# A change to a kernel

A Trainium2 kernel in raw Bass. Each change is traced through the code before it is run; then its result is given, and at the end why.

## The inputs

From the reference program:

~~~python
kernel_name = 'mk_sandwich_d2_jaxref_r8_55eb37'
~~~

The reference program's inputs, by name, type and shape:

~~~text
L0_attn_x: float32 [2, 1024, 256]
L0_attn_wq: float32 [256, 256]
L0_attn_wk: float32 [256, 64]
L0_attn_wv: float32 [256, 64]
L0_attn_wo: float32 [256, 256]
L0_ffn_W_fc: float32 [1024, 256]
L0_ffn_W_proj: float32 [256, 1024]
L1_attn_W_in: float32 [256, 1216]
L1_attn_W_out: float32 [512, 256]
L1_attn_dt_bias: float32 [64]
L1_attn_A_log: float32 [64]
L1_attn_D_param: float32 [64]
L1_attn_B_bias: float32 [64, 64]
L1_attn_C_bias: float32 [64, 64]
L1_attn_rope_freqs: float32 [64, 32]
L1_attn_norm_w: float32 [512]
L1_ffn_factors: float32 [8, 256, 256]
L1_ffn_bias: float32 [256]
~~~

## The kernel

This version passes the check below. Parts that the changes do not touch are left out, as marked.

~~~python
from contextlib import ExitStack
import numpy as np
import concourse.bass as bass
from concourse import mybir
F32 = mybir.dt.float32
BF16 = mybir.dt.bfloat16
ALU = mybir.AluOpType
ACT = mybir.ActivationFunctionType
AX = mybir.AxisListType.X
P = 128
BLOCKS = 4
ARENA = 43392
C = 256
KC = C // P
EPS_LN = 1e-5
H0, G0, D0, WIN = 16, 4, 16, 32
HPG = H0 // G0
SPLIT = 6 * D0
# ... lines 19 to 24 stand in the diff
HEADS, HD, NS = 64, 8, 64
DI = HEADS * HD
ROT = NS // 2
EPS_SS = 1e-6
Q = 64
# ... lines 30 to 36 stand in the diff
        n = i + 1
        if n <= 4:
            nh = 4 // n
# ... lines 40 to 77 left out
        self.region, self.used = region, 0
    def take(self, *shape, dt=F32, parts=P):
        n = int(np.prod(shape))
        words = n if dt == F32 else (n + 1) // 2
        flat = self.region[0:parts, self.used:self.used + words]
        self.used += words
        if dt != F32:
            flat = flat.bitcast(dt)
        assert self.used <= self.region.shape[1], self.used
        if len(shape) == 1:
            return flat
        names = "abcdef"[:len(shape)]
        return flat.rearrange(f"p ({' '.join(names)}) -> p {' '.join(names)}", **dict(zip(names, shape)))
def build(nc, x, wq, wk, wv, wo, w_fc, w_proj, w_in, w_out, dt_bias, a_log, d_param, b_bias, c_bias, freqs, norm_w,
          factors, bias, ident_d, cos_d, sin_d, masks_d, reset_d, pick_d, spread_d, steps_d, heads_d, out):
    NB, T, _ = x.shape
    NT = T // P
# ... lines 95 to 98 left out
    with ctx:
        def sb(name, shape, dt=F32):
            return ctx.enter_context(nc.sbuf_tensor(name, shape, dt))
        def sem(name):
            return ctx.enter_context(nc.semaphore(name))
        PS = ctx.enter_context(nc.psum_tensor("PS", [P, 8, 512], F32))
        def psb(bank, n=1):
            return PS[:, bank, :].bitcast(BF16)
        ident = sb("ident", [P, P])
# ... lines 108 to 115 left out
        w_in_s = sb("w_in_s", [P, KC, 2 * DI + 3 * NS])
# ... lines 117 to 120 left out
        dtb = sb("dtb", [P, HEADS])
        dpar = sb("dpar", [P, HEADS])
        rate = sb("rate", [P, 1])
# ... lines 124 to 126 left out
        X = sb("X", [P, NT, C])
        S = sb("S", [P, NT, C])
        XN = S
        XT = sb("XT", [P, KC, T])
        bst = sb("bst", [P, NT, 6])
        mv = sb("mv", [P, NT, 2])
        var = sb("var", [P, 2 * NT])
        power = sb("power", [P, 2 * NT])
        rstd = sb("rstd", [P, 2 * NT])
# ... lines 136 to 140 left out
        arena = Arena(region)
# ... lines 142 to 173 left out
        arena = Arena(region)
# ... lines 175 to 183 left out
        onesc = sbl("onesc", [P, 1])
        touch = sbl("touch", [P, 1])
        gs = sbl("gs", [P, NT])
        arena = Arena(region)
        arena.used = spare_at
# ... lines 189 to 193 left out
        arena.used = attention_used
        XF = arena.take(NT, C)
        arena.used = attention_used
        TW = arena.take(2, 2048)
# ... lines 198 to 203 left out
        ternary_used = arena.used
        setup_used = attention_used + 4096
        arena = Arena(region)
        XS = arena.take(NT, DI)
        XV = arena.take(4, T)
        XW = arena.take(NT, DI)
        ELT = arena.take(NT, HEADS)
        CD = arena.take(PAIRS, T // Q)
# ... lines 212 to 231 stand in the diff
        arena.used = shared
        T1 = arena.take(2, T)
        T2 = arena.take(2, T)
        PB1 = arena.take(2, T)
        PB2 = arena.take(T)
        PC1 = arena.take(2, T)
        PC2 = arena.take(T)
        BT = arena.take(2, NT, P)
        DD = arena.take(2, T)
# ... lines 241 to 244 left out
        arena.used = max(arena.used, setup_used, prep_used)
# ... lines 246 to 249 left out
        NL = arena.take(HEADS, Q, dt=BF16)
# ... lines 251 to 258 left out
        arena.used = small_at
# ... lines 260 to 267 left out
        arena.used = shared
# ... lines 269 to 272 left out
        sources_d = nc.dram_tensor("sources_scratch", (HEADS, 3, T), BF16, kind="Internal").ap()
        turns_d = nc.dram_tensor("turns_scratch", (PAIRS, 3, 8, P), BF16, kind="Internal").ap()
        s_w = sem("weights_loaded")
# ... lines 276 to 280 left out
        s_rt = sem("root_ready")
# ... lines 282 to 337 left out
        s_inc = sem("in_proj_copied")
        s_ab = sem("dt_abs_ready")
        s_lg = sem("dt_log_ready")
        s_bd = sem("bc_dup_ready")
        s_bdt = sem("bc_dup_transposed")
        s_xv = sem("bc_rows_ready")
        s_dt = sem("dt_ready")
        s_dtt = sem("dt_transposed")
        s_dtc = sem("dt_t_ready")
        s_ix = sem("x_projected")
        s_xc = sem("x_projection_copied")
        s_rst = sem("reset_loaded")
# ... lines 350 to 355 stand in the diff
        s_lc = sem("chunk_decays_masked")
        s_eh = sem("decay_exps_ready")
        s_tk = sem("decays_transposed")
        s_tkc = sem("decays_by_token_ready")
# ... lines 360 to 366 left out
        s_nl = sem("decay_weights_loaded")
        s_mv0 = sem("first_rows_loaded")
        s_mv = sem("rows_loaded")
        s_prep = sem("token_factors_ready")
        s_zm = sem("phases_ready")
        s_nz = sem("negative_turn_weights_ready")
        s_t1 = sem("sines_ready")
# ... lines 374 to 403 left out
        NLOAD = 13
# ... lines 405 to 409 left out
        def rooted(b, name):
            return b * len(ROOTS) + ROOTS.index(name) + 1
        @block.sync
        def _(sp):
# ... lines 414 to 422 left out
            ):
                sp.dma_start(dst, src, allow_slow_non_contiguous=True).then_inc(s_first, 16)
# ... lines 425 to 435 left out
            ):
                sp.dma_start(dst, src, allow_slow_non_contiguous=True).then_inc(s_w, 16)
# ... lines 438 to 453 left out
            for b in range(NB):
# ... lines 455 to 475 left out
                sp.dma_start(RST, reset_d).then_inc(s_rst, 16)
                sp.wait_ge(s_lp, b + 1)
                sp.dma_start(parts_d[:, 0:3, :], LP).then_inc(s_lps, 16)
                sp.wait_ge(s_lps, (b + 1) * 16)
# ... lines 480 to 502 stand in the diff
                        if not (last and k >= 2):
                            swap(it * 4 + k + 2, k)
# ... lines 505 to 520 left out
        def _(pool):
# ... lines 522 to 525 left out
            def loop_constants():
                pool.wait_ge(s_qxt, NT)
                pool.wait_ge(s_w, 16 * NLOAD)
# ... lines 529 to 614 left out
            def root(b, name, dst, lo=0, hi=NT):
                pool.wait_ge(s_va, rooted(b, name))
                nc.gpsimd.tensor_tensor(dst[:, lo:hi], var[:, lo:hi], power[:, lo:hi], ALU.pow).then_inc(s_rt, 1)
# ... lines 618 to 627 left out
            for b in range(NB):
                root(b, "att", rstd)
                for i in range(NT):
# ... lines 631 to 638 left out
                    ):
                        src = part[:, r, H0:20, :].unsqueeze(2)
# ... lines 641 to 651 left out
                root(b, "ff_b", rstd, NT - 2, NT)
                for half in range(2):
                    for k in range(1, HK):
                        pool.wait_ge(s_hq, b * 16 + half * HK + k + 1)
                        nc.gpsimd.tensor_tensor(HQ[:, 0], HQ[:, 0], HQ[:, k], ALU.add)
                        pool.drain()
                    pool.drain().then_inc(s_hs, 1)
                for half in range(2):
                    g = slice(4 * half, 4 * half + 4)
# ... lines 661 to 675 stand in the diff
                        pool.wait_ge(s_pm, at(b, n))
                        nc.gpsimd.tensor_tensor(PB1[:, r], PB1[:, r], PB2, ALU.add).then_inc(s_bb, 1)
                slots(0)
# ... lines 679 to 681 left out
                if b + 1 < NB:
                    pool.wait_ge(s_yd, (b + 1) * PAIRS)
# ... lines 684 to 688 left out
        def _(act):
# ... lines 690 to 697 left out
            nc.scalar.mul(nident[:], ident[:], -1.0).then_inc(s_wb, 1)
            weights = [w1T.rearrange("p k h -> p (k h)"), w2T.rearrange("p k c -> p (k c)")]
            def late_constants(n):
                act.wait_ge(s_wtp, n + 1)
                src = PS[:, MAX_BANKS[n % 3], :]
                if n == 0:
                    nc.scalar.copy(rows[:], src[:, 0:4 * PAIRS].rearrange("p (k r) -> p k r", k=4)).then_inc(s_wtc, 1)
# ... lines 705 to 707 left out
                    nc.scalar.copy(heads, heads_f.rearrange("p (k c) -> p k c", k=4)).then_inc(s_kc, 1)
                    act.drain()
                    act.wait_ge(s_fz, 13 * 16)
                else:
# ... lines 712 to 714 left out
                    nc.scalar.copy(weights[u // 4][:, (u % 4) * 512:(u % 4 + 1) * 512], src).then_inc(s_wtc, 1)
# ... lines 716 to 719 left out
            for b in range(NB):
                transposed_input(b, 0)
                act.wait_ge(s_one, b + 1)
                for i in range(NT + 2):
# ... lines 724 to 732 left out
                    if 0 < i <= NT:
# ... lines 734 to 738 left out
                        nc.scalar.copy(dst, SP1[:, n % 2, 0:H0, :].unsqueeze(2).to_broadcast(list(dst.shape))).then_inc(s_qxq, 1)
# ... lines 740 to 751 left out
                for step in plan:
                    kind, i = step[:2]
                    if kind == "score":
                        act.wait_ge(s_st, b * nunits + u + 1)
                        act.wait_ge(s_pv, b * nunits + max(u - 2 * G0 + 1, 0))
                        nc.scalar.activation(PB[:, u % (2 * G0), :], PS[:, 2 + u % 2, :], ACT.Exp).then_inc(s_p, 1)
# ... lines 758 to 760 left out
                    elif kind == "local2":
                        act.wait_ge(s_slu, b * NT + i + 1)
                        nc.scalar.activation(PLE[:], PL[:], ACT.Exp).then_inc(s_ple, 1)
                    elif kind == "local3":
                        act.wait_ge(s_ol, b * NT + i + 1)
                        act.wait_ge(s_ot, b * NT + max(i - 1, 0))
                        nc.scalar.copy(OL2[:, i % 2, :], PS[:, 7, :]).then_inc(s_olc, 1)
                    elif kind == "rows":
                        act.wait_ge(s_mst, b * NT + i + 1)
                        act.wait_ge(s_mr, (b * NT + i) * 48)
                        nc.scalar.copy(MS[:], psb(7)[0:3 * H0, 0:P]).then_inc(s_ms, 1)
                    elif kind == "flush":
                        act.wait_ge(s_pv, b * nunits + sum(s[0] == "score" and s[1] <= i for s in plan))
                        act.wait_ge(s_ot, b * NT + i)
                        nc.scalar.copy(OG[:], PS[:, 4, :]).then_inc(s_og, 1)
# ... lines 776 to 778 left out
                    elif kind == "out3":
                        act.wait_ge(s_wo, b * NT + i + 1)
                        nc.scalar.copy(S[:, i, :], PS[:, 7, 0:C]).then_inc(s_s, 1)
                if b == 0:
                    nc.scalar.activation(rate[64:128], alog[64:128], ACT.Exp)
                    act.drain()
                    nc.scalar.mul(rate[64:128], rate[64:128], -1.0).then_inc(s_na, 1)
                transposed_input(b, 1, 0, 4)
                for half in range(2):
# ... lines 788 to 803 left out
                    for c in range(KC):
                        act.wait_ge(s_yf, b * 4 + half * 2 + c + 1)
                        act.wait_ge(s_y, b * 4 + half * 2)
                        nc.scalar.copy(YF[:, c], PS[:, 5 + c, :]).then_inc(s_yfc, 1)
                    act.wait_ge(s_wts, 32 * half)
                    for j in range(2):
# ... lines 810 to 847 stand in the diff
                    nc.scalar.activation(T1[:, k % 2], PS[:, 0:2, :].rearrange("p k t -> p (k t)"), ACT.Sin,
                                         scale=-6.283185).then_inc(s_t1, 1)
                def spread_decays(n, k):
                    act.wait_ge(s_ss, at(b, n, 2))
                    nc.scalar.copy(DEC[:, k % 2, :, 1:16],
                                   CD[:, bass.ds(n, 1), 0:15].to_broadcast([P, 16, 15])).then_inc(s_d0, 1)
# ... lines 854 to 858 left out
                def decays(n, k):
                    act.wait_ge(s_dp, at(b, n))
                    act.wait_ge(s_mt, at(b, n, 2))
                    nc.scalar.activation(DD[:, k % 2], PS[:, 0:2, :].rearrange("p k t -> p (k t)"),
                                         ACT.Exp).then_inc(s_de, 1)
                def out_copy(n, k):
                    act.wait_ge(s_yt, at(b, n))
                    act.wait_ge(s_yi, at(b, n, 2))
                    nc.scalar.copy(YC[:, k % 2], PS[:, 6, :]).then_inc(s_yc, 1)
# ... lines 868 to 881 left out
                def slots(it, first, last):
                    for k in range(4):
                        n = it * 4 + k
                        spread_decays(n, k)
                        if not (last and k >= 2):
                            sines(n + 2, k)
                        turn_copy(n, k, 0)
                        if not (first and k == 0):
                            out_copy(n - 1, k + 3)
                        decays(n, k)
# ... lines 892 to 899 stand in the diff
                with act.Fori(1, LAST) as it:
                    slots(it, False, False)
                slots(LAST, False, True)
                out_copy(PAIRS - 1, 1)
                for i in range(NT + 2):
# ... lines 905 to 908 left out
                    if 0 < i <= NT:
# ... lines 910 to 912 left out
                        nc.scalar.activation(GQ, XS[:, n, :], ACT.Square, accum_out=gs[:, n:n + 1]).then_inc(s_sq, 1)
                        act.wait_ge(s_gt, b * NT + n + 1)
                        act.wait_ge(s_so, b * NT + max(n - 1, 0))
                        nc.scalar.copy(GT[:, n % 2], PS[:, 2 + n % 2, :].rearrange("p (k t) -> p k t", k=4)).then_inc(s_gtc, 1)
                    if i > 1:
                        n = i - 2
                        act.wait_ge(s_so, b * NT + n + 1)
                        nc.scalar.copy(S[:, n, :], PS[:, 4 + n % 2, 0:C]).then_inc(s_s, 1)
                transposed_input(b, 3)
        @block.vector
        def _(dve):
# ... lines 924 to 932 left out
            def root():
                dve.drain().then_inc(s_va, 1)
# ... lines 935 to 945 left out
            def normalized(b, name, X=X, lo=0, hi=NT):
                dve.wait_ge(s_rt, rooted(b, name))
                for i in range(lo, hi):
                    nc.vector.tensor_scalar(XN[:, i, :], X[:, i, :], mv[:, i, 0:1], rstd[:, i:i + 1], ALU.subtract,
                                            ALU.mult).then_inc(s_xn, 1)
            def added(b, name, block, lo, hi, rms=False):
                w = slice(lo, hi)
                dve.wait_ge(s_rt, rooted(b, name))
# ... lines 954 to 967 left out
            for b in range(NB):
# ... lines 969 to 973 left out
                for i in range(NT):
# ... lines 975 to 980 left out
                    bc = lambda t, a, e: t[:, i, a:e].unsqueeze(1).to_broadcast([P, 20, e - a])
# ... lines 982 to 996 left out
                for step in plan:
                    kind, i = step[:2]
                    if kind == "max":
                        _, _, h, nh, k0, nk = step
                        dve.wait_ge(s_sm, b * npieces + p + 1)
                        src = PS[:, MAX_BANKS[p % 3], 0:nh * nk * P].rearrange("p (h k) -> p h k", h=nh)
                        nc.vector.reduce_max(MB[:, h:h + nh, k0 // 4], src, AX).then_inc(s_smu, 1)
                        p += 1
                    elif kind == "local1":
# ... lines 1006 to 1009 left out
                        nc.vector.tensor_tensor(PL[:].rearrange("p (h k) -> p h k", h=H0), sl,
                                                ML[:].unsqueeze(2).to_broadcast([P, H0, WIN]), ALU.subtract).then_inc(s_slu, 1)
# ... lines 1012 to 1015 left out
                    elif kind == "split":
# ... lines 1017 to 1029 left out
                        nc.vector.tensor_tensor(MX[:, 2, :], NR[:], MX[:, 1, :], ALU.subtract).then_inc(s_mx, 1)
                        dve.drain()
                    elif kind == "out1":
                        if b == 0 and i == NT - 1:
                            dve.wait_ge(s_w, 16 * NLOAD)
# ... lines 1035 to 1048 left out
                        nc.vector.tensor_tensor(AG2[:], AG[:], AL[:], ALU.add).then_inc(s_at, 1)
# ... lines 1050 to 1053 left out
                for u in range(2 * HK):
                    if b == 0 and u == HK:
                        dve.wait_ge(s_fac, 32)
                        nc.vector.tensor_reduce(fsum[:], fac.rearrange("p k r e -> p k e r"), AX, ALU.add).then_inc(s_fs, 1)
# ... lines 1058 to 1063 stand in the diff
                    nc.vector.tensor_scalar(var[:, lo:hi], PS[:, 4, lo:hi], 1.0 / HID, EPS_FF, ALU.mult, ALU.add)
                    root()
                    moments(S, lo, hi, b * BLOCKS * NT + NT)
                    dve.wait_ge(s_rt, rooted(b, f"ffq_{half}"))
                    scaled_variance(lo, hi)
# ... lines 1069 to 1120 stand in the diff
                    dve.wait_ge(s_bb, at(b, n, 1))
                    dve.wait_ge(s_bc, at(b, n, 1))
                    dve.wait_ge(s_yt, at(b, n, 2))
                    g = lambda j: rows[:, j, bass.ds(n, 1)]
                    nc.vector.scalar_tensor_tensor(PB1[:, k % 2], XV[:, 0], g(0), T1[:, k % 2], ALU.add, ALU.mult)
                    nc.vector.scalar_tensor_tensor(PB2, XV[:, 1], g(1), T2[:, k % 2], ALU.add, ALU.mult)
                    nc.vector.scalar_tensor_tensor(PC1[:, k % 2], XV[:, 2], g(2), T1[:, k % 2], ALU.add, ALU.mult)
                    nc.vector.scalar_tensor_tensor(PC2, XV[:, 3], g(3), T2[:, k % 2], ALU.add, ALU.mult).then_inc(s_pm, 1)
                def rotated_c(n, k):
                    dve.wait_ge(s_pm, at(b, n))
                    nc.vector.tensor_tensor(PC1[:, k % 2], PC1[:, k % 2], PC2, ALU.add).then_inc(s_bc, 1)
                def mixing(n, k):
# ... lines 1133 to 1135 left out
                    nc.vector.tensor_tensor(MT[:, k % 2].rearrange("p (k t) -> p k t", k=2), PS[:, 2:4, :],
                                            DD[:, k % 2].rearrange("p (k t) -> p k t", k=2), ALU.mult).then_inc(s_mt, 1)
                    dve.wait_ge(s_zc, at(b, n))
                    dve.wait_ge(s_d0, at(b, n))
                    nc.vector.tensor_tensor_scan(SS[:, k % 2].rearrange("p e k -> p (e k)"),
                                                 DEC[:, k % 2].rearrange("p e k -> p (e k)"),
                                                 PS[:, 5, 15:271], 0.0, ALU.mult, ALU.add).then_inc(s_ss, 1)
                def pair_outputs(n):
                    dve.wait_ge(s_yi, at(b, n + 1))
                    e = ELT[:, :, bass.ds(n * 2, 4)].unsqueeze(3).to_broadcast([P, NT, 4, HD])
                    y = PS[:, 7, :].rearrange("p (y t e d) -> p y t e d", y=2, t=NT, d=HD)
                    own = XS[:, :, bass.ds(n * 16, 32)].rearrange("p t (e d) -> p t e d", d=HD)
                    d = dpar[:, bass.ds(n * 2, 4)].unsqueeze(1).unsqueeze(3).to_broadcast([P, NT, 4, HD])
                    nc.vector.tensor_tensor(YT, y[:, 0], e, ALU.mult)
                    nc.vector.tensor_tensor(own, own, d, ALU.mult)
                    dve.drain()
                    nc.vector.tensor_tensor(YT, YT, y[:, 1], ALU.add)
                    dve.drain()
                    nc.vector.tensor_tensor(own, own, YT, ALU.add).then_inc(s_yd, 2)
# ... lines 1155 to 1162 stand in the diff
                            pair_outputs(n - 3)
                slots(0, True, False)
                with dve.Fori(1, LAST) as it:
                    slots(it, False, False)
                slots(LAST, False, True)
                mixing(PAIRS - 1, 3)
                pair_outputs(PAIRS - 2)
                def gate(i):
                    dve.wait_ge(s_sz, b * NT + i + 1)
                    nc.vector.tensor_tensor(XS[:, i, :], XS[:, i, :], SZ[:, i % 2], ALU.mult).then_inc(s_gg, 1)
# ... lines 1173 to 1176 left out
                def rank_out(lo, hi):
                    for i in range(lo, hi):
                        dve.wait_ge(s_f, b * NT + i + 1)
                        nc.vector.scalar_tensor_tensor(S[:, i, :], PS[:, i % 4, 0:C], RANK ** -0.5, bias_s[:],
                                                       ALU.mult, ALU.add).then_inc(s_s, 1)
# ... lines 1182 to 1197 left out
                dve.wait_ge(s_rt, rooted(b, "gq_0"))
# ... lines 1199 to 1206 left out
                dve.wait_ge(s_rt, rooted(b, "gq_1"))
# ... lines 1208 to 1222 left out
        def _(pe):
            mm = nc.tensor.matmul
            tr = nc.tensor.transpose
            pe.wait_ge(s_first, 16 * NFIRST)
            pe.wait_ge(s_wb, 1)
            def late_constants(n):
# ... lines 1229 to 1239 left out
                for q in range(4):
                    if u < 4:
                        k, h = u // 2, (u % 2) * 4 + q
                        src = TW[:, 0, h * C + k * P:h * C + (k + 1) * P]
                    else:
                        h, k = (u - 4) * 2 + q // 2, q % 2
                        src = TW[:, 1, k * HID + h * P:k * HID + (h + 1) * P]
                    last = tr(PS[:, MAX_BANKS[n % 3], q * P:(q + 1) * P], src, ident[:])
                last.then_inc(s_wtp, 1)
            def transpose_input(b, block, lo=0, hi=NT):
                for i in range(lo, hi):
                    if block in (1, 2) and i == 1:
                        pe.wait_ge(s_s, b * BLOCKS * NT + block * NT)
                    pe.wait_ge(s_xn, b * BLOCKS * NT + block * NT + i + 1)
                    pe.wait_ge(s_xt, b * BLOCKS * NT + block * NT + max(i - 1, 0))
                    for k in range(KC):
                        last = tr(PS[:, 6 + i % 2, k * P:(k + 1) * P], XN[:, i, k * P:(k + 1) * P], ident[:])
                    last.then_inc(s_xtp, 1)
            def transposed(b, block, hi=NT):
                pe.wait_ge(s_xt, b * BLOCKS * NT + block * NT + hi)
            for b in range(NB):
                transpose_input(b, 0)
                transposed(b, 0)
                for i in range(NT + 2):
# ... lines 1264 to 1278 left out
                    if i >= 2:
                        n = i - 2
                        pe.wait_ge(s_w, 16 * NLOAD)
# ... lines 1282 to 1300 left out
                for step in plan:
# ... lines 1302 to 1326 left out
                    elif kind == "local3":
                        pe.wait_ge(s_w, 16 * NLOAD)
# ... lines 1329 to 1340 left out
                    elif kind == "rows":
                        pe.wait_ge(s_w, 16 * NLOAD)
# ... lines 1343 to 1393 left out
                for half in range(2):
# ... lines 1395 to 1413 left out
                    if half == 1:
                        pe.wait_ge(s_va, rooted(b, "ffq_0"))
# ... lines 1416 to 1419 left out
                    for j in range(2):
                        for i in range(2):
                            for c in range(KC):
                                last = tr(PS[:, (7, 5)[j], i * C + c * P:i * C + (c + 1) * P],
                                          YF[:, c, (2 * j + i) * P:(2 * j + i + 1) * P], ident[:])
                        last.then_inc(s_y, 1)
                def project_steps(i):
                    pe.wait_ge(s_inc, b * NT + max(i - 1, 0))
                    for c in range(KC):
                        last = mm(PS[:, 2 + i % 2, 0:3 * NS], XT[:, c, i * P:(i + 1) * P], w_in_s[:, c, 2 * DI:],
                                  start=c == 0, stop=c == KC - 1)
                    last.then_inc(s_in, 1)
                def project_x(i):
# ... lines 1433 to 1461 stand in the diff
                        for q in range(4):
                            last = mm(PS[32 * q:32 * q + 32, 6 + i % 2, k * P:(k + 1) * P], v,
# ... lines 1464 to 1479 stand in the diff
                    pe.wait_ge(s_de, at(b, n, 3))
                    for half in range(2):
                        z, turns = PS[:, half, :], flat(MV[0:96, bass.ds(it, 1), half * 512:(half + 1) * 512])
                        mm(z, flat(FZ[0:96, bass.ds(n, 1), :]), turns, start=True, stop=False)
                        mm(z, whole[:, 0], ones_r, start=False, stop=False)
                        mm(z, whole[:, 1], ones_r, start=False, stop=False)
                        last = mm(z, flat(NFZ[0:96, bass.ds(n, 1), :]), turns, start=False, stop=True)
                    last.then_inc(s_zm, 1)
                def decay_args(it, k, ahead):
                    n = it * 4 + k
                    if ahead:
                        pe.wait_ge(s_t1, at(b, n + 2))
# ... lines 1492 to 1506 left out
                def gram(n, k, half):
                    r = k % 2
                    if half == 0:
                        pe.wait_ge(s_w, 16 * NLOAD)
# ... lines 1511 to 1564 left out
                def slots(it, first, last_):
                    for k in range(4):
                        n = it * 4 + k
                        if not (first and k == 0):
                            outputs(n - 1, k + 3)
                        turn(n, k, 0)
                        decay_args(it, k, not (last_ and k >= 2))
                        gram(n, k, 0)
# ... lines 1573 to 1579 stand in the diff
                        elif not last_:
                            phases(it + 1, k - 1)
                        if not (first and k == 0):
                            turn_outputs(n - 1, k + 3)
                pe.wait_ge(s_nz, 1)
                pe.wait_ge(s_fz, 13 * 16)
# ... lines 1586 to 1595 stand in the diff
                    slots(it, False, False)
                slots(LAST, False, True)
                outputs(PAIRS - 1, 3)
                turn_outputs(PAIRS - 1, 3)
                pe.wait_ge(s_yd, (b + 1) * PAIRS)
# ... lines 1601 to 1630 left out
def constants(T):
# ... lines 1632 to 1643 left out
    return dict(
        ident=np.eye(P, dtype=np.float32), cos=by_tile(cos), sin=by_tile(sin), masks=masks,
# ... lines 1646 to 1678 left out
~~~

## The check

Each version is built for the chip and then run in the instruction-level simulator with its race detector on. The run must end, and the outputs must be finite and agree with the reference within bounds. A version can fail by a data race, a semaphore race, a deadlock, NaN or inf, wrong values, a read of memory that it has not written, or a refusal by the build. The simulator fills memory that was never written with NaN and refuses most reads of bytes that still belong to an earlier tile.

## Change 1, to the kernel above

~~~diff
--- before.py
+++ after.py
@@ -19,6 +19,7 @@
 NEG = -1e30
 QX_BANKS = ((0, 1, 2), (3, 6, 7))
 MAX_BANKS = (0, 1, 5)
+X_BANKS = (0, 1, 2, 3, 2, 3, 2, 3)
 EPS_FF = float(np.finfo(np.float32).eps)
 HID, GROUP = 1024, 64
 HK = HID // P
@@ -30,7 +31,7 @@
 PAIRS = HEADS // 2
 ROUND = 1.5 * 2.0 ** 23
 RANK = 8
-ROOTS = ("att", "att_a", "ff_a", "att_b", "ff_b", "ffq_0", "ffo_0", "ss_0", "ffq_1", "ffo_1", "ss_1", "bc",
+ROOTS = ("att", "att_a", "ff_a", "att_b", "ff_b", "ffq_0", "ffo_0", "ss_0", "ffq_1", "ffo_1", "ss_1", "bc_0", "bc_1",
          "gq_0", "go_0", "rk_0", "gq_1", "go_1", "rk_1", "out_0", "out_1")
 def attention_plan(NT):
     def pieces(i):
@@ -212,20 +213,22 @@
         MV = arena.take(PAIRS // 4, T, dt=BF16)
         shared = arena.used
         BCD = arena.take(NT, 3 * NS)
-        BSQ = arena.take(NT, 2 * NS)
+        DT = arena.take(NT, 2, HEADS)
         DTA = arena.take(NT, HEADS)
         DTE = arena.take(NT, HEADS)
-        WT = DTA
+        arena.used = shared + 4 * T
+        BSQ = arena.take(NT, 2 * NS)
         BN = arena.take(NT, 2 * NS)
-        DT = arena.take(NT, 2, HEADS)
         CUM = arena.take(T)
         LH = arena.take(T)
         LRES = BSQ.rearrange("p t n -> p (t n)")
         LP = arena.take(3, T, dt=BF16)
+        arena.used = shared + 10 * T
         ELH = arena.take(T)
         WH = arena.take(T)
-        LCH = DTE.rearrange("p t h -> p (t h)").rearrange("p (r k) -> p r k", r=PAIRS)
         LQ = arena.take(3, T, dt=BF16)
+        LCH = arena.take(PAIRS, T // Q)
+        WT = arena.take(NT, HEADS)
         RST = LQ.rearrange("p q t -> p (q t)").bitcast(F32)[:, 0:T]
         LN, LS = WH, CUM
         prep_used = arena.used
@@ -350,6 +353,7 @@
         s_lh = sem("decays_ready")
         s_lp = sem("parts_ready")
         s_cum = sem("sums_of_steps_ready")
+        s_sc = sem("decays_scaled")
         s_ln = sem("log_steps_ready")
         s_lq = sem("source_parts_ready")
         s_lqs = sem("source_parts_stored")
@@ -480,23 +484,24 @@
                 sp.wait_ge(s_fz, 13 * 16)
                 cum = parts_d[0:HEADS].rearrange("(i q) a t -> (q a) i t", q=8)
                 low = parts_d[HEADS:].rearrange("(i q) a t -> (q a) i t", q=8)
-                for lo, hi, done in ((0, 1, s_mv0), (1, PAIRS // 4, s_mv)):
+                def load_rows(lo, hi, done):
                     for q in range(3):
                         sp.dma_start(MV[32 * q:32 * q + 32, lo:hi], cum[:, lo:hi]).then_inc(done, 16)
                     sp.dma_start(MV[96:128, lo:hi], low[:, lo:hi]).then_inc(done, 16)
-                sp.wait_ge(s_lq, b + 1)
-                sp.dma_start(sources_d, LQ[64:128]).then_inc(s_lqs, 16)
-                sp.wait_ge(s_lqs, (b + 1) * 16)
-                for a in range(3):
-                    sp.dma_start(NL[64 + 16 * a:80 + 16 * a], sources_d[:, a].rearrange("h (k s) -> k h s", s=Q)
-                                 ).then_inc(s_nl, 16)
                 def swap(n, k):
                     sp.wait_ge(s_t1, at(b, n))
                     for q in range(4):
                         sp.dma_start(T2[32 * q:32 * q + 32, k % 2, :],
                                      T1[32 * (q ^ 1):32 * (q ^ 1) + 32, k % 2, :]).then_inc(s_t2[k % 2], 16)
-                sp.wait_ge(s_prep, b + 1)
+                load_rows(0, 1, s_mv0)
+                sp.wait_ge(s_lq, b + 1)
+                sp.dma_start(sources_d, LQ[64:128]).then_inc(s_lqs, 16)
                 swap(0, 0)
+                sp.wait_ge(s_lqs, (b + 1) * 16)
+                for a in range(3):
+                    sp.dma_start(NL[64 + 16 * a:80 + 16 * a], sources_d[:, a].rearrange("h (k s) -> k h s", s=Q)
+                                 ).then_inc(s_nl, 16)
+                load_rows(1, PAIRS // 4, s_mv)
                 swap(1, 1)
                 def slots(it, last):
                     for k in range(4):
@@ -661,15 +666,8 @@
                     root(b, f"ffq_{half}", rstd, g.start, g.stop)
                     root(b, f"ffo_{half}", coef, g.start, g.stop)
                     root(b, f"ss_{half}", rstd, g.start, g.stop)
-                root(b, "bc", rstd, 0, 2 * NT)
-                pool.wait_ge(s_lp, b + 1)
-                nc.gpsimd.tensor_tensor(LQ[64:128, 0], LS[64:128], onesc[64:128].to_broadcast([HEADS, T]), ALU.mult)
-                pool.drain()
-                nc.gpsimd.tensor_tensor(LS[64:128], LS[64:128], LQ[64:128, 0], ALU.subtract)
-                pool.drain()
-                nc.gpsimd.tensor_copy(LQ[64:128, 1], LS[64:128])
-                pool.drain()
-                nc.gpsimd.tensor_tensor(LQ[64:128, 2], LS[64:128], LQ[64:128, 1], ALU.subtract).then_inc(s_lq, 1)
+                for g in range(2):
+                    root(b, f"bc_{g}", rstd, NT * g, NT * g + NT)
                 def slots(it):
                     for k in range(4):
                         n, r = it * 4 + k, k % 2
@@ -810,38 +808,47 @@
                         act.wait_ge(s_y, b * 4 + half * 2 + j + 1)
                         i = half * 4 + 2 * j
                         nc.scalar.copy(S[:, i:i + 2, :].rearrange("p t c -> p (t c)"), PS[:, (7, 5)[j], :]).then_inc(s_s, 2)
+                def copy_x(i):
+                    act.wait_ge(s_ix, b * NT + i + 1)
+                    nc.scalar.copy(XS[:, i, :], PS[:, X_BANKS[i], :]).then_inc(s_xc, 1)
+                def copy_bc(i):
+                    act.wait_ge(s_bdt, b * NT + i + 1)
+                    nc.scalar.copy(XV[:, :, i * P:(i + 1) * P],
+                                   PS[:, 6 + i % 2, :].rearrange("p (k t) -> p k t", k=4)).then_inc(s_xv, 1)
                 for g in range(2):
+                    w = slice(4 * g, 4 * g + 4)
                     transposed_input(b, 2, 4 * g, 4 * g + 4)
                     for i in range(4 * g, 4 * g + 4):
                         act.wait_ge(s_in, b * NT + i + 1)
                         nc.scalar.copy(BCD[:, i, :], PS[:, 2 + i % 2, 0:3 * NS]).then_inc(s_inc, 1)
-                def copy_x(i):
-                    act.wait_ge(s_ix, b * NT + i + 1)
-                    nc.scalar.copy(XS[:, i, :], PS[:, i % 4, :]).then_inc(s_xc, 1)
-                act.wait_ge(s_ab, b + 1)
-                nc.scalar.activation(DTE, DTA, ACT.Abs)
-                act.drain()
-                nc.scalar.activation(DTE, DTE, ACT.Exp, scale=-1.0)
+                    act.wait_ge(s_ab, 2 * b + g + 1)
+                    nc.scalar.activation(DTE[:, w], DTA[:, w], ACT.Abs)
+                    act.drain()
+                    nc.scalar.activation(DTE[:, w], DTE[:, w], ACT.Exp, scale=-1.0)
+                    if g == 0:
+                        for i in range(2):
+                            copy_x(i)
                 act.drain()
                 nc.scalar.activation(DTE, DTE, ACT.Ln, bias=1.0).then_inc(s_lg, 1)
-                for i in range(3):
+                for i in (2, 3):
                     copy_x(i)
+                copy_x(4)
                 act.wait_ge(s_cum, b + 1)
                 nc.scalar.activation(LN[64:128], PS[64:128, 4:6, :].rearrange("p k t -> p (k t)"), ACT.Ln,
                                      scale=float(NS) ** -0.5).then_inc(s_ln, 1)
-                for i in range(3, NT):
-                    copy_x(i)
+                copy_x(5)
+                for i in range(4):
+                    copy_bc(i)
+                act.wait_ge(s_sc, b + 1)
+                nc.scalar.activation(ELH[64:128], LH[64:128], ACT.Exp)
+                for i in range(4, NT - 1):
+                    copy_bc(i)
                 act.wait_ge(s_lh, b + 1)
-                nc.scalar.activation(ELH[64:128], LH[64:128], ACT.Exp)
                 nc.scalar.activation(WH[64:128], WH[64:128], ACT.Exp).then_inc(s_eh, 1)
-                for i in range(NT):
-                    act.wait_ge(s_bdt, b * NT + i + 1)
-                    nc.scalar.copy(XV[:, :, i * P:(i + 1) * P],
-                                   PS[:, 6 + i % 2, :].rearrange("p (k t) -> p k t", k=4)).then_inc(s_xv, 1)
                 act.wait_ge(s_tk, b + 1)
-                nc.scalar.copy(ELT, PS[:, 1, :].rearrange("p (t h) -> p t h", t=NT))
-                nc.scalar.activation(CD, PS[:, 3, :].rearrange("p (r k) -> p r k", r=PAIRS), ACT.Exp)
-                nc.scalar.copy(WT, PS[:, 2, :].rearrange("p (t h) -> p t h", t=NT)).then_inc(s_tkc, 1)
+                nc.scalar.copy(ELT, PS[:, 4, :].rearrange("p (t h) -> p t h", t=NT))
+                nc.scalar.copy(WT, PS[:, 2, :].rearrange("p (t h) -> p t h", t=NT))
+                nc.scalar.activation(CD, PS[:, 3, :].rearrange("p (r k) -> p r k", r=PAIRS), ACT.Exp).then_inc(s_tkc, 1)
                 def sines(n, k):
                     act.wait_ge(s_zm, at(b, n))
                     act.wait_ge(s_pm, at(b, n, 2))
@@ -892,8 +899,11 @@
                         turn_copy(n, k, 1)
                         if k % 2 == 1 and not (last and k == 3):
                             inputs(n + 1, k + 1)
-                for k in range(2):
-                    sines(k, k)
+                sines(0, 0)
+                copy_bc(NT - 1)
+                for i in (6, 7):
+                    copy_x(i)
+                sines(1, 1)
                 act.wait_ge(s_prep, b + 1)
                 inputs(0, 0)
                 slots(0, True, False)
@@ -1058,6 +1068,33 @@
                     dve.wait_ge(s_rl, b * 16 + u + 1)
                     nc.vector.tensor_tensor(hT[:, u % HK, (u // HK) * 512:(u // HK + 1) * 512], RL[:, u % 2],
                                             RL[:, u % 2], ALU.mult).then_inc(s_hh, 1)
+                def step_inputs(g):
+                    w = slice(4 * g, 4 * g + 4)
+                    dve.wait_ge(s_inc, b * NT + 4 * g + 4)
+                    nc.vector.tensor_tensor(DTA[:, w], BCD[:, w, 2 * NS:], dtb[:].unsqueeze(1).to_broadcast([P, 4, HEADS]),
+                                            ALU.add).then_inc(s_ab, 1)
+                def squares(g):
+                    w = slice(4 * g, 4 * g + 4)
+                    nc.vector.tensor_tensor(BSQ[:, w], BCD[:, w, 0:2 * NS], BCD[:, w, 0:2 * NS], ALU.mult)
+                def bc_mean_square(g):
+                    w, v = slice(4 * g, 4 * g + 4), slice(NT * g, NT * g + NT)
+                    dve.drain()
+                    nc.vector.tensor_reduce(var[:, v], BSQ[:, w].rearrange("p t (w n) -> p (t w) n", w=2), AX, ALU.add)
+                    dve.drain()
+                    nc.vector.tensor_scalar(var[:, v], var[:, v], 1.0 / NS, EPS_SS, ALU.mult, ALU.add)
+                    root()
+                def bc_normalized(g):
+                    w, v = slice(4 * g, 4 * g + 4), slice(NT * g, NT * g + NT)
+                    dve.wait_ge(s_rt, rooted(b, f"bc_{g}"))
+                    nc.vector.tensor_tensor(BN[:, w].rearrange("p t (w n) -> p t w n", w=2),
+                                            BCD[:, w, 0:2 * NS].rearrange("p t (w n) -> p t w n", w=2),
+                                            rstd[:, v].rearrange("p (t w) -> p t w", w=2).unsqueeze(3).to_broadcast([P, 4, 2, NS]),
+                                            ALU.mult).then_inc(s_bd, 1)
+                def steps_twice(g):
+                    w = slice(4 * g, 4 * g + 4)
+                    for c in range(2):
+                        last = nc.vector.scalar_tensor_tensor(DT[:, w, c], DTA[:, w], 1e-30, DTE[:, w], ALU.max, ALU.add)
+                    last.then_inc(s_dt, 1)
                 for half in range(2):
                     lo, hi = 4 * half, 4 * half + 4
                     dve.wait_ge(s_qs, b * 2 + half + 1)
@@ -1069,52 +1106,57 @@
                     added(b, f"ffo_{half}", 1, lo, hi, rms=True)
                     moments(X, lo, hi)
                     variance(lo, hi)
+                    if half == 1:
+                        step_inputs(0)
+                        squares(0)
                     normalized(b, f"ss_{half}", X, lo, hi)
-                dve.wait_ge(s_inc, (b + 1) * NT)
-                nc.vector.tensor_tensor(DTA, BCD[:, :, 2 * NS:], dtb[:].unsqueeze(1).to_broadcast([P, NT, HEADS]),
-                                        ALU.add).then_inc(s_ab, 1)
-                nc.vector.tensor_tensor(BSQ, BCD[:, :, 0:2 * NS], BCD[:, :, 0:2 * NS], ALU.mult)
-                dve.drain()
-                nc.vector.tensor_reduce(var[:, 0:2 * NT], BSQ.rearrange("p t (w n) -> p (t w) n", w=2), AX, ALU.add)
-                dve.drain()
-                nc.vector.tensor_scalar(var[:, 0:2 * NT], var[:, 0:2 * NT], 1.0 / NS, EPS_SS, ALU.mult, ALU.add)
+                bc_mean_square(0)
+                step_inputs(1)
+                squares(1)
+                bc_mean_square(1)
+                bc_normalized(0)
                 dve.wait_ge(s_lg, b + 1)
-                nc.vector.scalar_tensor_tensor(DT[:, :, 0], DTA, 1e-30, DTE, ALU.max, ALU.add)
-                nc.vector.scalar_tensor_tensor(DT[:, :, 1], DTA, 1e-30, DTE, ALU.max, ALU.add).then_inc(s_dt, 1)
-                root()
-                dve.wait_ge(s_rt, rooted(b, "bc"))
+                steps_twice(0)
+                steps_twice(1)
+                bc_normalized(1)
                 dve.wait_ge(s_dtt, b + 1)
                 dve.wait_ge(s_rst, (b + 1) * 16)
                 nc.vector.tensor_tensor_scan(CUM, RST, PS[:, 4:6, :].rearrange("p k t -> p (k t)"), 0.0, ALU.mult, ALU.add).then_inc(s_cum, 1)
                 dve.drain()
-                nc.vector.tensor_scalar(LH, CUM, rate[:], None, ALU.mult)
+                nc.vector.tensor_scalar(LH, CUM, rate[:], None, ALU.mult).then_inc(s_sc, 1)
                 dve.drain()
+                nc.vector.tensor_copy(LP[:, 0], LH)
+                dve.drain()
+                nc.vector.tensor_tensor(LRES, LH, LP[:, 0], ALU.subtract)
+                dve.drain()
+                nc.vector.tensor_copy(LP[:, 1], LRES)
+                dve.drain()
+                nc.vector.tensor_tensor(LP[:, 2], LRES, LP[:, 1], ALU.subtract).then_inc(s_lp, 1)
                 lh, ls = (a[64:128].rearrange("h (k s) -> h k s", s=Q) for a in (LH, LS))
                 dve.wait_ge(s_ln, b + 1)
                 nc.vector.tensor_tensor(LS[64:128], LH[64:128], LN[64:128], ALU.subtract)
                 dve.drain()
                 nc.vector.tensor_tensor(WH[64:128].rearrange("h (k s) -> h k s", s=Q),
                                         lh[:, :, Q - 1:Q].to_broadcast([HEADS, T // Q, Q]), ls, ALU.subtract).then_inc(s_lh, 1)
-                nc.vector.tensor_copy(LP[:, 0], LH)
-                nc.vector.memset(PS[:, 5, :], 0.0)
-                dve.drain()
-                nc.vector.tensor_tensor(LRES, LH, LP[:, 0], ALU.subtract)
                 nc.vector.tensor_tensor(LCH[64:128], lh[:, :, Q - 1].unsqueeze(1).to_broadcast([HEADS, PAIRS, T // Q]),
                                         spread[64:128, 0:PAIRS].unsqueeze(2).to_broadcast([HEADS, PAIRS, T // Q]),
                                         ALU.mult).then_inc(s_lc, 1)
+                nc.vector.tensor_copy(LQ[64:128, 0], LS[64:128])
                 dve.drain()
-                nc.vector.tensor_copy(LP[:, 1], LRES)
+                nc.vector.tensor_tensor(LS[64:128], LS[64:128], LQ[64:128, 0], ALU.subtract)
                 dve.drain()
-                nc.vector.tensor_tensor(LP[:, 2], LRES, LP[:, 1], ALU.subtract).then_inc(s_lp, 1)
+                nc.vector.tensor_copy(LQ[64:128, 1], LS[64:128])
                 dve.drain()
-                nc.vector.tensor_tensor(BN.rearrange("p t (w n) -> p t w n", w=2),
-                                        BCD[:, :, 0:2 * NS].rearrange("p t (w n) -> p t w n", w=2),
-                                        rstd[:].rearrange("p (t w) -> p t w", w=2).unsqueeze(3).to_broadcast([P, NT, 2, NS]),
-                                        ALU.mult).then_inc(s_bd, 1)
+                nc.vector.tensor_tensor(LQ[64:128, 2], LS[64:128], LQ[64:128, 1], ALU.subtract).then_inc(s_lq, 1)
+                nc.vector.memset(PS[:, 5, :], 0.0)
+                def weighted(lo, hi):
+                    dve.wait_ge(s_xc, b * NT + hi)
+                    return nc.vector.tensor_tensor(XW[:, lo:hi].rearrange("p t (h d) -> p (t h) d", d=HD),
+                                                   XS[:, lo:hi].rearrange("p t (h d) -> p (t h) d", d=HD),
+                                                   WT[:, lo:hi].rearrange("p t h -> p (t h)").unsqueeze(2).to_broadcast(
+                                                       [P, (hi - lo) * HEADS, HD]), ALU.mult)
                 dve.wait_ge(s_tkc, b + 1)
-                nc.vector.tensor_tensor(XW.rearrange("p t (h d) -> p (t h) d", d=HD), XS.rearrange("p t (h d) -> p (t h) d", d=HD),
-                                        WT.rearrange("p t h -> p (t h)").unsqueeze(2).to_broadcast([P, NT * HEADS, HD]),
-                                        ALU.mult).then_inc(s_prep, 1)
+                weighted(0, 6)
                 def products(n, k):
                     dve.wait_ge(s_t2[k % 2], b * PAIRS * 32 + (n - k % 2) * 32 + 64)
                     dve.wait_ge(s_g, at(b, n, 2))
@@ -1155,8 +1197,12 @@
                 def slots(it, first, last):
                     for k in range(4):
                         n = it * 4 + k
+                        if first and k == 0:
+                            dve.wait_ge(s_xv, (b + 1) * NT)
                         products(n, k)
-                        if not (first and k == 0):
+                        if first and k == 0:
+                            weighted(6, NT).then_inc(s_prep, 1)
+                        else:
                             mixing(n - 1, k + 3)
                         rotated_c(n, k)
                         if k % 2 == 1 and not (first and k == 1):
@@ -1433,29 +1479,13 @@
                     if i == 2:
                         pe.wait_ge(s_inc, (b + 1) * NT)
                     if i > 3:
-                        pe.wait_ge(s_xc, b * NT + i - 3)
+                        pe.wait_ge(s_xc, b * NT + i - 1)
                     for c in range(KC):
-                        last = mm(PS[:, i % 4, :], XT[:, c, i * P:(i + 1) * P], w_in_s[:, c, DI:2 * DI], start=c == 0,
+                        last = mm(PS[:, X_BANKS[i], :], XT[:, c, i * P:(i + 1) * P], w_in_s[:, c, DI:2 * DI], start=c == 0,
                                   stop=c == KC - 1)
                     last.then_inc(s_ix, 1)
-                for g in range(2):
-                    transpose_input(b, 2, 4 * g, 4 * g + 4)
-                    transposed(b, 2, 4 * g + 4)
-                    for i in range(4 * g, 4 * g + 4):
-                        project_steps(i)
-                    for i in ((0, 1), (2,))[g]:
-                        project_x(i)
-                pe.wait_ge(s_w, 16 * NLOAD)
-                pe.wait_ge(s_dt, b + 1)
-                for i in range(NT):
-                    last = tr(PS[:, 4 + i // 4, (i % 4) * P:(i % 4 + 1) * P],
-                              DT[:, i].rearrange("p c h -> p (c h)"), ident[:])
-                last.then_inc(s_dtt, 1)
-                for i in range(3, NT):
-                    project_x(i)
-                pe.wait_ge(s_xc, (b + 1) * NT)
-                pe.wait_ge(s_bd, b + 1)
-                for i in range(NT):
+                def expand(i):
+                    pe.wait_ge(s_bd, 2 * b + i // 4 + 1)
                     pe.wait_ge(s_xv, b * NT + max(i - 1, 0))
                     for k in range(4):
                         v = BN[:, i].rearrange("p (w i two) -> p w two i", w=2, two=2)[:, k // 2, k % 2]
@@ -1464,16 +1494,32 @@
                                       nident[:] if k % 2 == 1 and q % 2 == 0 else ident[:],
                                       start=True, stop=True, tile_position=(0, 32 * q))
                     last.then_inc(s_bdt, 1)
+                for g in range(2):
+                    transpose_input(b, 2, 4 * g, 4 * g + 4)
+                    transposed(b, 2, 4 * g + 4)
+                    for i in range(4 * g, 4 * g + 4):
+                        project_steps(i)
+                    for i in range(2 * g, 2 * g + 2):
+                        project_x(i)
                 pe.wait_ge(s_w, 16 * NLOAD)
+                for i in range(NT):
+                    if i % 4 == 0:
+                        pe.wait_ge(s_dt, 2 * b + i // 4 + 1)
+                    last = tr(PS[:, 4 + i // 4, (i % 4) * P:(i % 4 + 1) * P],
+                              DT[:, i].rearrange("p c h -> p (c h)"), ident[:])
+                last.then_inc(s_dtt, 1)
+                for i in (4, 5):
+                    project_x(i)
+                for i in range(NT - 1):
+                    expand(i)
                 pe.wait_ge(s_eh, b + 1)
-                for k, src in ((1, ELH), (2, WH)):
+                pe.wait_ge(s_xc, b * NT + 6)
+                for k, src in ((4, ELH), (2, WH)):
                     for i in range(NT):
                         tr(PS[:, k, i * HEADS:(i + 1) * HEADS], src[64:128, i * P:(i + 1) * P], ident[64:128, 64:128])
                 pe.wait_ge(s_lc, b + 1)
                 mm(PS[:, 3, :], spread[64:128, PAIRS:], LCH[64:128].rearrange("h r k -> h (r k)"),
                    start=True, stop=True).then_inc(s_tk, 1)
-                pe.wait_ge(s_tkc, b + 1)
-                pe.wait_ge(s_xv, (b + 1) * NT)
                 flat = lambda a: a.rearrange("r o c -> r (o c)")
                 def phases(it, k):
                     n = it * 4 + k
@@ -1573,7 +1619,7 @@
                         turn(n, k, 1)
                         gram(n, k, 1)
                         chunk_sums(n, k)
-                        if first and k == 0:
+                        if first and k == 1:
                             pe.wait_ge(s_mv, (b + 1) * 4 * 16)
                         if k == 0:
                             phases(it, 3)
@@ -1586,10 +1632,16 @@
                 pe.wait_ge(s_fzz, 2)
                 pe.wait_ge(s_kc, 1)
                 pe.wait_ge(s_mv0, (b + 1) * 4 * 16)
-                for k in range(3):
-                    if k:
-                        pe.wait_ge(s_t1, b * PAIRS + k)
+                phases(0, 0)
+                expand(NT - 1)
+                for i in (6, 7):
+                    if i == 6:
+                        pe.wait_ge(s_tkc, b + 1)
+                    project_x(i)
+                for k in (1, 2):
+                    pe.wait_ge(s_t1, b * PAIRS + k)
                     phases(0, k)
+                pe.wait_ge(s_xv, (b + 1) * NT)
                 pe.wait_ge(s_nl, (b + 1) * 3 * 16)
                 slots(0, True, False)
                 with pe.Fori(1, LAST) as it:
~~~

### Trace

1. Hunks in order.
 - X_BANKS maps x tiles to PSUM banks 0,1,2,3,2,3,2,3. ROOTS splits "bc" into bc_0 and bc_1.
 - Arena: DT, BSQ, BN, CUM, LH, LP, ELH, WH and LQ move; LCH and WT get their own space.
 - New semaphore s_sc.
 - SP: the s_prep wait before swap(0,0) goes; row loads, the LQ store, NL loads and swaps are reordered.
 - Pool: the LQ split is removed; two roots of 8 columns replace one.
 - ACT: copy_x, copy_bc and exps are reordered; ELT reads bank 4.
 - DVE: step_inputs, squares and so on by halves; the LQ split is added; the bank 5 memset is moved; weighted comes in two parts.
 - PE: project_x in four places, expand split 7+1, ELH to bank 4, s_tkc, s_xv and s_mv waits moved.

2. Arena, with T=1024, NT=8, words from `shared`: BCD 0-1536, DT -2560, DTA -3072, DTE -3584. BSQ 4096-5120, BN -6144, CUM -7168, LH -8192, LP -9728. ELH 10240-11264, WH -12288, LQ -13824, LCH -14336, WT -14848. Over these lie T1 0-2048, T2 -4096, PB1 -6144, PB2 -7168, PC1 -9216, PC2 -10240, BT -12288, DD -14336, then buffers in left-out lines. Main-stage writers are checked below.

3. Can SP's swap(0,0) overwrite live bytes without the s_prep wait? T2 covers DT's tail, DTA and DTE. WT is no longer DTA, nor LCH in DTE. The swap waits s_t1, from sines(0,0), which waits s_zm from phases(0,0). PE got there after `pe.wait_ge(s_dt, 2 * b + i // 4 + 1)` and the DT transposes. DTA and DTE are last read by the instructions that raise s_dt. Closed.

4. sines(0,0) writes T1 words 0-1024, inside BCD. BCD's last readers are bc_normalized(0) and (1). expand(4) waits s_bd 2b+2 and precedes phases(0,0) on PE. sines(1,1) also covers DT's start, read by PE earlier. Closed.

5. products(0) writes PB1[0] (BSQ, DVE only), PB2 (CUM, DVE only), PC1[0] (LH) and PC2 (LP's tail). ACT reads LH for ELH before s_eh; PE follows to s_tk, ACT to s_tkc, and DVE waits s_tkc. LP's store is over at SP's s_lps wait, before swap(0,0), whose s_t2 products waits. products(1) covers BN in PB1[1]; expand(7) reads BN, and DVE waits s_xv (b+1)*8 before products(0). Closed.

6. ELH and WH lie under BT, LQ and LCH under DD. ACT writes BT and DD only after `act.wait_ge(s_prep, b + 1)`. LQ's DMA read ends at SP's s_lqs wait, before the NL loads; PE waits s_nl before slots, and decays wait s_dp from PE. WT's overlay is in left-out lines; the ACT slot writers come after s_prep. RST's move falls under a left-out wait on SP, so no finding can rest on it.

7. Does step_inputs(0) inside half 1 deadlock? It waits s_inc 8b+4. PE and ACT have passed their ff loops by then, since ffo_1 needed the S copies; PE transposes tiles 0-3 from ss_0 and projects steps 0-3, and ACT copies them. ACT then waits s_ab 2b+1, which this call raises. ss_1 normalization follows, then PE's g=1. s_ab, s_bd and s_dt each rise twice per batch, matching 2b+g+1. No cycle.

8. Roots: Pool order ss_1, bc_0, bc_1 matches DVE's root() order. var[0:8] is rewritten after DVE waited s_rt for ss_1; Pool's bc_0 write to rstd[0:8] follows root()'s drain, behind normalized(ss_1). bc_1 uses columns 8-16. The rstd slice of 8 splits as 4x2, matching BN's [P,4,2,64].

9. DTE on ACT: Abs, drain, Exp per half, then a drain, then Ln over all 8 tiles and s_lg. DVE waits s_lg before steps_twice. Each half's DTA is behind an s_ab wait. Closed.

10. x banks by hand. Tiles 0,1 go to banks 0,1 in g=0. Tile 2 waits s_inc 8, so step banks 2,3 are empty. Tile 4 waits s_xc 3 (tile 2 copied), tile 5 waits 4. Bank 2 takes WH and bank 3 the LCH product after s_xc 6; tile 6 waits s_tkc, after ACT read both. phases(0,0) into banks 0,1 also follows s_xc 6. For gram in banks 2,3: PE waited s_t1 at 2, and sines(1,1) follows copy_x(6),(7) in ACT's queue, which the Trainium skill's PSUM page calls strict FIFO. Closed.

11. Bank 4 for ELH: PE waits s_eh, after ACT's LN read; that followed s_cum from the scan. ELT is copied before s_tkc, which PE waits before the slots. Bank 5's memset follows s_ln, so the LN read is over; it precedes products in DVE's queue, and the first chunk_sums comes after gram. The waits inside gram are left out.

12. Chain check: DT transposes come before project_x(4) on PE. ACT does Ln, copies 2,3,4, then waits s_cum; the scan needs only s_dtt and s_rst. copy_bc(0..3) pair with expands waiting s_xv i-1; s_sc comes from DVE without waiting on ACT's later work. copy_bc(4..6), s_lh, s_eh, s_tk, s_tkc follow. sines(0,0), copy_bc(7), copy_x(6,7), sines(1,1) match PE's phases(0,0), expand(7), project_x(6,7), phases(0,1), phases(0,2). DVE gets s_t2 from swap(0,0) and then gives s_prep. No cycle.

13. Values on DVE: the LP and LQ splits have a drain after each step that feeds the next. WH reads LS before LS is reduced, in queue order with a drain between. LQ lies over RST, last read by the earlier scan. MV rows: k=0 of the first slot calls phases(0,3), row block 0 under s_mv0; k=1 calls phases(1,0) after the moved s_mv wait. Same formulas, legal dtypes.

14. Weighing: no printed line shows a fault. The riskiest new access is the early swap into T2 over DT, DTA and DTE; it is closed by PE's s_dt wait ahead of phases(0,0) and the s_t1 wait. The remaining risk is in left-out lines, namely RST's load wait and WT's overlay. The forecast is a pass.

Verdict before the run: it passes the check (chance of passing: 79 in 100).

### Result

The version passed the check. It also gave the right result on a Trainium2 chip.

## Why change 1 passed

A near version failed with a data race:

~~~text
PsumBankConflict: PSUM bank conflict (core 0): DVE READ(PS) and the earlier Activation READ(PS) both use PSUM bank 4, partitions 64-95, and nothing orders them: the earlier instruction is Activation instruction #357 and engine DVE is only synchronized with Activation instructions through #354.
Prior Instruction I-1948 : ACT Activation wait:S[dt_transposed]>=1 out=[dt.float32@region_set+2805760:[[43392, 64], [1, 1024]]] in=[dt.float32@PS_set+264192:[[4096, 64], [1, 1024]], 0, 0.125, 0] func=ActivationFunctionType.Ln  update:S[log_steps_ready]++1
[cut]
~~~

From that version to this one:

~~~diff
--- before.py
+++ after.py
@@ -354,4 +354,5 @@
         s_lp = sem("parts_ready")
         s_cum = sem("sums_of_steps_ready")
+        s_sc = sem("decays_scaled")
         s_ln = sem("log_steps_ready")
         s_lq = sem("source_parts_ready")
@@ -832,12 +833,12 @@
                 for i in (2, 3):
                     copy_x(i)
-                act.wait_ge(s_dtt, b + 1)
+                copy_x(4)
+                act.wait_ge(s_cum, b + 1)
                 nc.scalar.activation(LN[64:128], PS[64:128, 4:6, :].rearrange("p k t -> p (k t)"), ACT.Ln,
                                      scale=float(NS) ** -0.5).then_inc(s_ln, 1)
-                for i in (4, 5):
-                    copy_x(i)
+                copy_x(5)
                 for i in range(4):
                     copy_bc(i)
-                act.wait_ge(s_cum, b + 1)
+                act.wait_ge(s_sc, b + 1)
                 nc.scalar.activation(ELH[64:128], LH[64:128], ACT.Exp)
                 for i in range(4, NT - 1):
@@ -1121,7 +1122,7 @@
                 dve.wait_ge(s_dtt, b + 1)
                 dve.wait_ge(s_rst, (b + 1) * 16)
-                nc.vector.tensor_tensor_scan(CUM, RST, PS[:, 4:6, :].rearrange("p k t -> p (k t)"), 0.0, ALU.mult, ALU.add)
+                nc.vector.tensor_tensor_scan(CUM, RST, PS[:, 4:6, :].rearrange("p k t -> p (k t)"), 0.0, ALU.mult, ALU.add).then_inc(s_cum, 1)
                 dve.drain()
-                nc.vector.tensor_scalar(LH, CUM, rate[:], None, ALU.mult).then_inc(s_cum, 1)
+                nc.vector.tensor_scalar(LH, CUM, rate[:], None, ALU.mult).then_inc(s_sc, 1)
                 dve.drain()
                 nc.vector.tensor_copy(LP[:, 0], LH)
~~~

The easiest place to break is PSUM banks 4 and 5, where PE leaves the transposed DT. Both the DVE scan and ACT's Ln read `PS[:, 4:6, :]`, the Ln on partitions 64 to 127. `act.wait_ge(s_cum, b + 1)` before the Ln, fed by `.then_inc(s_cum, 1)` on the scan itself, puts the Ln after the scan.

In the near version the Ln waited `s_dtt` and the scan also waited only `s_dtt` for that data, while `s_cum` rose on the later `LH` scaling. The message shows this: the prior instruction, I-1948, is the Ln with `wait:S[dt_transposed]>=1`, and a DVE read of bank 4, partitions 64-95, is unordered with it. The cut message does not name the DVE instruction, but it must come before DVE's `s_ln` wait, which would order it after the Ln, and the scan is the only DVE read of bank 4 printed between the `s_lg` and `s_ln` waits.

Two reads still conflict: the message says so, and the Trainium skill's PSUM page gives ScalarE-read against VectorE-read on one bank and quadrant as a measured collision. The `LH` dependency moved to the new `s_sc`, which `ELH` waits on. DVE's later `memset(PS[:, 5, :], 0.0)` follows its `s_ln` wait, and PE's write of `ELH` into bank 4 follows `s_eh`, so both come after the Ln.

The trace in hindsight. The forecast was right. Step 11 decided it, with step 12: the Ln read "followed s_cum from the scan", and the scan "needs only s_dtt and s_rst". Step 14 ranked the early swap into T2 as riskiest, while the near version's run broke at the two bank 4 reads. Left-out lines carried RST's load wait (step 6), WT's overlay (steps 6 and 14) and the waits inside gram (step 11). The clean run settles these for the simulator, and the chip gave the right result.

To carry over. When ACT and DVE both read one PSUM bank and quadrant, check that one engine's read is ordered after the other's, for instance by a wait on a semaphore raised by the other's read. A shared wait on the producer does not order the two reads.
